# Mixing phase: router logits derived from the projected second norm, with a shorter, fully unrolled tile pipeline

A Trainium2 kernel in raw Bass, reviewed for correctness before it was run.

## The reference

~~~python
import numpy as np
import jax
import jax.numpy as jnp
def _softmax(x, axis=-1):
    return jax.nn.softmax(x, axis=axis)
def _gelu(x):
    return jax.nn.gelu(x, approximate=True)
def _silu(x):
    return jax.nn.silu(x)
def _sigmoid(x):
    return jax.nn.sigmoid(x)
def _layernorm(x, axis=-1, eps=1e-05):
    m = jnp.mean(x, axis=axis, keepdims=True)
    v = jnp.var(x, axis=axis, keepdims=True)
    return (x - m) / jnp.sqrt(v + eps)
def _scatter_add(tgt, idx, src, axis=0):
    return tgt.at[idx].add(src)
def _segment_sum(src, seg, n):
    return jax.ops.segment_sum(src, seg, n)
kernel_name = 'mk_perceiver_d1_seqx_r4_c825d0'
def setup_inputs(seed: int=0):
    np.random.seed(seed)
    _w = jnp.asarray
    def _rec_inputs():
        import jax
        import jax.numpy as jnp
        _rk = jax.random.key(seed)
        x = 7.22e-05 + 1 * jax.random.normal(jax.random.fold_in(_rk, 1), (32, 32, 1024), jnp.float32)
        _lenS = 32 - jax.random.randint(jax.random.fold_in(_rk, 7), (32,), 0, max(1, 32 // 4) + 1, jnp.int32)
        _lenS2 = 257 - jax.random.randint(jax.random.fold_in(_rk, 8), (32,), 0, max(1, 257 // 4) + 1, jnp.int32)
        _ctx_4096P = jax.random.normal(jax.random.fold_in(_rk, 11), (32, 16, 1024), jnp.float32)
        _ctx_4096c = jax.random.dirichlet(jax.random.fold_in(_rk, 511), 0.3 * jnp.ones((16,), jnp.float32), (32, 257))
        _ctx_4096t = jnp.einsum('bsk,bkd->bsd', _ctx_4096c, _ctx_4096P)
        _ctx_4096t = _ctx_4096t * jax.lax.rsqrt(jnp.mean(jnp.square(_ctx_4096t)) + 1e-12) * 0.953939
        ctx_4096 = 4.13588e-05 + 0.999923 * (_ctx_4096t + 0.3 * jax.random.normal(jax.random.fold_in(_rk, 611), (32, 257, 1024), jnp.float32))
        return (x, ctx_4096)
    x, ctx_4096 = _rec_inputs()
    def _L0_xattn_setup():
        import jax, jax.numpy as jnp
        import numpy as np
        DIM = 1024
        NUM_HEADS = 32
        NUM_KV_HEADS = 8
        HEAD_DIM = DIM // NUM_HEADS
        KV_DIM = DIM // (NUM_HEADS // NUM_KV_HEADS)
        B, S = (1, 512)
        key = jax.random.key(seed)
        ks = jax.random.split(key, 7)
        w_scale = DIM ** (-0.5)
        return {'query': jax.random.normal(ks[0], (B, S, DIM), jnp.float32), 'key': jax.random.normal(ks[1], (B, S, DIM), jnp.float32), 'value': jax.random.normal(ks[2], (B, S, DIM), jnp.float32), 'Wq': jax.random.normal(ks[3], (DIM, DIM), jnp.float32) * w_scale, 'Wk': jax.random.normal(ks[4], (DIM, KV_DIM), jnp.float32) * w_scale, 'Wv': jax.random.normal(ks[5], (DIM, KV_DIM), jnp.float32) * w_scale, 'Wo': jax.random.normal(ks[6], (DIM, DIM), jnp.float32) * w_scale}
    _L0_xattn_all = _L0_xattn_setup()
    _L0_xattn_in = {k: v for k, v in _L0_xattn_all.items() if k in ('Wq', 'Wk', 'Wv', 'Wo')}
    del _L0_xattn_all
    def _L0_attn_setup():
        import jax, jax.numpy as jnp
        import numpy as np
        B, C, L = (32, 128, 1024)
        key = jax.random.key(seed)
        k1, = jax.random.split(key, 1)
        minibatch = jax.random.normal(k1, (B, C, L), dtype=jnp.float32)
        eta = jnp.zeros((1,), dtype=jnp.float32)
        return {'minibatch': minibatch, 'eta': eta}
    _L0_attn_all = _L0_attn_setup()
    _L0_attn_in = {k: v for k, v in _L0_attn_all.items() if k in ('eta',)}
    del _L0_attn_all
    def _L0_ffn_setup():
        import jax, jax.numpy as jnp
        import numpy as np
        TOP_K = 2
        key = jax.random.key(seed)
        k1, k2, k3 = jax.random.split(key, 3)
        B, S, H, O, E = (2048, 1, 1024, 1024, 8)
        x = jax.random.normal(k1, (B, S, H), dtype=jnp.float32)
        gate_w = jax.random.normal(k2, (H, E), dtype=jnp.float32) * 0.02
        expert_w = jax.random.normal(k3, (E, H, O), dtype=jnp.float32) * 0.02
        return {'x': x, 'gate_w': gate_w, 'expert_w': expert_w}
    _L0_ffn_all = _L0_ffn_setup()
    _L0_ffn_in = {k: v for k, v in _L0_ffn_all.items() if k in ('gate_w', 'expert_w')}
    del _L0_ffn_all
    return {'x': x, 'ctx_4096': ctx_4096, 'L0_xattn_Wq': _L0_xattn_in['Wq'], 'L0_xattn_Wk': _L0_xattn_in['Wk'], 'L0_xattn_Wv': _L0_xattn_in['Wv'], 'L0_xattn_Wo': _L0_xattn_in['Wo'], 'L0_attn_eta': _L0_attn_in['eta'], 'L0_ffn_gate_w': _L0_ffn_in['gate_w'], 'L0_ffn_expert_w': _L0_ffn_in['expert_w']}
def reference(x, ctx_4096, L0_xattn_Wq, L0_xattn_Wk, L0_xattn_Wv, L0_xattn_Wo, L0_attn_eta, L0_ffn_gate_w, L0_ffn_expert_w):
    import jax
    import jax.numpy as jnp
    def _L0_xattn_ref(query, key, value, Wq, Wk, Wv, Wo):
        import jax, jax.numpy as jnp
        import numpy as np
        DIM = 1024
        NUM_HEADS = 32
        NUM_KV_HEADS = 8
        HEAD_DIM = DIM // NUM_HEADS
        KV_DIM = DIM // (NUM_HEADS // NUM_KV_HEADS)
        B, S = (1, 512)
        b, sq, _ = query.shape
        _, sk, _ = key.shape
        rep = NUM_HEADS // NUM_KV_HEADS
        q = (query @ Wq).reshape(b, sq, NUM_HEADS, HEAD_DIM).transpose(0, 2, 1, 3)
        k = (key @ Wk).reshape(b, sk, NUM_KV_HEADS, HEAD_DIM).transpose(0, 2, 1, 3)
        v = (value @ Wv).reshape(b, sk, NUM_KV_HEADS, HEAD_DIM).transpose(0, 2, 1, 3)
        k = jnp.repeat(k, rep, axis=1)
        v = jnp.repeat(v, rep, axis=1)
        scale = HEAD_DIM ** (-0.5)
        scores = jnp.einsum('bhqd,bhkd->bhqk', q, k) * scale
        probs = jax.nn.softmax(scores, axis=-1)
        out = jnp.einsum('bhqk,bhkd->bhqd', probs, v)
        out = out.transpose(0, 2, 1, 3).reshape(b, sq, DIM)
        return out @ Wo
    def _L0_attn_ref(minibatch, eta):
        import jax, jax.numpy as jnp
        import numpy as np
        B, C, L = (32, 128, 1024)
        logits = jnp.einsum('bcl,bdl->bcd', minibatch, minibatch)
        logits_new = jnp.max(logits, axis=-1, keepdims=True) - logits
        probs = jax.nn.softmax(logits_new, axis=-1)
        read = jnp.einsum('bcd,bdl->bcl', probs, minibatch)
        return eta * read + minibatch
    def _L0_ffn_ref(x, gate_w, expert_w):
        import jax, jax.numpy as jnp
        import numpy as np
        TOP_K = 2
        E = gate_w.shape[-1]
        logits = jnp.einsum('bsh,he->bse', x, gate_w)
        topv, topi = jax.lax.top_k(logits, TOP_K)
        w = jax.nn.softmax(topv, axis=-1)
        onehot = jax.nn.one_hot(topi, E, dtype=x.dtype)
        w_e = jnp.einsum('bske,bsk->bse', onehot, w)
        out = jnp.einsum('bsh,eho,bse->bso', x, expert_w, w_e)
        return out
    x = x + _L0_xattn_ref(_layernorm(x, axis=-1), ctx_4096, ctx_4096, L0_xattn_Wq, L0_xattn_Wk, L0_xattn_Wv, L0_xattn_Wo)
    x = x + _L0_attn_ref(_layernorm(x, axis=-1), L0_attn_eta)
    x = x + _L0_ffn_ref(_layernorm(x, axis=-1), L0_ffn_gate_w, L0_ffn_expert_w)
    return x
_drawn_inputs = setup_inputs
def setup_inputs(seed=0):
    import zlib
    import numpy as np
    out = dict(_drawn_inputs(seed))
    spreads = {}
    factors = {}
    for name, (base, spread) in spreads.items():
        noise = np.random.default_rng([zlib.crc32(name.encode()), seed]).standard_normal(out[name].shape)
        drawn = base * np.exp(spread * noise) if base else spread * noise
        out[name] = jnp.asarray(drawn.astype(out[name].dtype))
    for name, factor in factors.items():
        out[name] = (out[name] * factor).astype(out[name].dtype)
    return out
~~~

## The kernel before

This version passed the check below.

Parts that the change does not touch are left out, as marked.

~~~python
from contextlib import ExitStack
import concourse.bass as bass
from concourse import mybir
ALU = mybir.AluOpType
ACT = mybir.ActivationFunctionType
AXX = mybir.AxisListType.X
F32 = mybir.dt.float32
F32R = mybir.dt.float32r
U32 = mybir.dt.uint32
I32 = mybir.dt.int32
P = 128
B = 32
SQ = 32
SK = 257
D = 1024
KC = D // P
NH, NG, DH = 32, 8, 32
REP = NH // NG
KV = NG * DH
NT = B * SQ // P
BT = P // SQ
SCALE = DH ** -0.5
EPS = 1e-5
E = 8
SKP = SK + 1
PASSES = ((0, 0), (0, 1), (1, 0))
SLOT = KC * D
SLOT_BYTES = 4 * SLOT
HIGH0, HIGH1, LOW0, LOW1, STAGE = (i * SLOT_BYTES for i in range(5))
class Shared:
    def __init__(self, nc, ctx):
        sb = lambda *a: ctx.enter_context(nc.sbuf_tensor(*a))
        sem = lambda n: ctx.enter_context(nc.semaphore(n))
# ... lines 34 to 44 left out
        self.banks = [ctx.enter_context(nc.psum_tensor(f"bank{i}", [P, 512], F32)) for i in range(8)]
# ... lines 46 to 51 left out
def pipelined(eng, n, step, head=1, tail=1):
# ... lines 53 to 59 left out
    for t in range(head + 2 * pairs, n):
        step(t, t % 2)
def wait_apart(eng, sem, value, passed):
    eng.wait_ge(sem, value)
    if not known(value):
        eng.sem_inc(passed, 1)
def known(t):
    return isinstance(t, int)
class Norm:
    def __init__(self, nc, ctx, name):
        self.stats = ctx.enter_context(nc.sbuf_tensor(name + "_stats", [P, 2, 6], F32))
        self.mean_var = ctx.enter_context(nc.sbuf_tensor(name + "_mean_var", [P, 2], F32))
        self.rstd = ctx.enter_context(nc.sbuf_tensor(name + "_rstd", [P, 1], F32))
        self.var_eps = ctx.enter_context(nc.sbuf_tensor(name + "_var_eps", [P, 1], F32))
        self.minus_half = ctx.enter_context(nc.sbuf_tensor(name + "_minus_half", [P, 1], F32))
        self.eps_added = ctx.enter_context(nc.semaphore(name + "_eps_added"))
        self.passed = ctx.enter_context(nc.semaphore(name + "_passed"))
        self.stats_ready = ctx.enter_context(nc.semaphore(name + "_stats_ready"))
        self.var_ready = ctx.enter_context(nc.semaphore(name + "_var_ready"))
        self.rstd_ready = ctx.enter_context(nc.semaphore(name + "_rstd_ready"))
    def on_vector(self, dve, t, out, src):
        for h in range(2):
            dve.bn_stats(self.stats[:, h, :], src[:, h * 512:(h + 1) * 512]).then_inc(self.stats_ready, 1)
        wait_apart(dve, self.stats_ready, 2 * t + 2, self.passed)
        dve.bn_aggr(self.mean_var[:, :], self.stats[:, :, :].rearrange("p a b -> p (a b)")).then_inc(self.var_ready, 1)
        dve.wait_ge(self.rstd_ready, t + 1)
        return dve.tensor_scalar(out, src, self.mean_var[:, 0:1], self.rstd[:, 0:1], ALU.subtract, ALU.mult)
    def start_gpsimd(self, pool):
        pool.memset(self.minus_half[:, :], -0.5).then_inc(self.eps_added, 1)
        pool.wait_ge(self.eps_added, 1)
    def on_gpsimd(self, pool, t):
        wait_apart(pool, self.var_ready, t + 1, self.passed)
        pool.tensor_scalar(self.var_eps[:, :], self.mean_var[:, 1:2], EPS, None, ALU.add).then_inc(self.eps_added, 1)
        pool.wait_ge(self.eps_added, t + 2)
        pool.tensor_tensor(self.rstd[:, :], self.var_eps[:, :], self.minus_half[:, :], ALU.pow).then_inc(self.rstd_ready, 1)
class LayerNorm:
    def __init__(self, nc, ctx, name):
        self.stats = ctx.enter_context(nc.sbuf_tensor(name + "_stats", [P, 2, 2, 6], F32))
        self.mean_var = ctx.enter_context(nc.sbuf_tensor(name + "_mean_var", [P, 2, 2], F32))
        self.rstd = ctx.enter_context(nc.sbuf_tensor(name + "_rstd", [P, 2], F32))
        self.var_eps = ctx.enter_context(nc.sbuf_tensor(name + "_var_eps", [P, 2], F32))
        self.minus_half = ctx.enter_context(nc.sbuf_tensor(name + "_minus_half", [P, 1], F32))
        self.eps_added = ctx.enter_context(nc.semaphore(name + "_eps_added"))
        self.stats_ready = ctx.enter_context(nc.semaphore(name + "_stats_ready"))
        self.var_ready = ctx.enter_context(nc.semaphore(name + "_var_ready"))
        self.rstd_ready = ctx.enter_context(nc.semaphore(name + "_rstd_ready"))
# ... lines 106 to 113 left out
    def normalize(self, dve, t, out, src):
        par = t % 2
        dve.wait_ge(self.rstd_ready, t + 1)
        return dve.tensor_scalar(out, src, self.mean_var[:, par, 0:1], self.rstd[:, par:par + 1], ALU.subtract, ALU.mult)
    def start_gpsimd(self, pool):
        pool.memset(self.minus_half[:, :], -0.5).then_inc(self.eps_added, 1)
        pool.wait_ge(self.eps_added, 1)
    def on_gpsimd(self, pool, t):
        par = t % 2
        pool.wait_ge(self.var_ready, t + 1)
        pool.tensor_scalar(self.var_eps[:, par:par + 1], self.mean_var[:, par, 1:2], EPS, None, ALU.add).then_inc(self.eps_added, 1)
        pool.wait_ge(self.eps_added, t + 2)
        pool.tensor_tensor(self.rstd[:, par:par + 1], self.var_eps[:, par:par + 1], self.minus_half[:, :], ALU.pow).then_inc(self.rstd_ready, 1)
GT = 256
NQ = B * SQ // GT
GB = GT // SQ
UNITS = KC // 2
# ... lines 131 to 137 left out
TURNED_BY_SCALAR = (1, 4, 7)
def attend(nc, sh, x, wq, wk, wv, wo, context, q_dram, k_dram, vlast_dram):
    with ExitStack() as ctx:
        sb = lambda *a: ctx.enter_context(nc.sbuf_tensor(*a))
        sem = lambda n: ctx.enter_context(nc.semaphore(n))
# ... lines 143 to 145 left out
        KB = 1024
# ... lines 147 to 205 left out
        STEPS = B + 2
        def stage(b):
            return b < B, b + 1 < B, 1 <= b <= B, 2 <= b <= B + 1
        def copies_before(a, i):
            return 9 * a + i
        def copy_turned(eng, copy, a, i):
            if a >= 1:
                eng.wait_ge(pv_done, a)
            eng.wait_ge(turned, NG * a + i + 1)
            copy(pT[:, i, :], turn_ps).then_inc(turn_copied, 1)
        block = ctx.enter_context(nc.Block())
# ... lines 217 to 279 left out
        def _(pool):
# ... lines 281 to 296 left out
            for part in range(2):
                pool.memset(kT[part][:, :, :, SK:SKP].bitcast(F32), 0.0).then_inc(pads_ready, 1)
            pool.wait_ge(xT_done, 2 * NT)
            pool.wait_ge(kl_l_ready, 1)
            def load_qcat(b):
# ... lines 302 to 329 left out
        def _(act):
# ... lines 331 to 347 left out
            def q_high(g, *units):
                if g >= 2:
                    act.wait_ge(q_stored[g % 2], 32 * (g // 2))
                for u in units:
                    act.wait_ge(q_done, UNITS * g + u + 1)
                    act.activation(qs[g % 2][0][:, :, 2 * u:2 * u + 2, :].rearrange("p b m q -> p m b q"),
                                   q_ps(UNITS * g + u)[:, :].rearrange("p (m b q) -> p m b q", m=2, q=SQ), ACT.Copy, scale=SCALE).then_inc(q_h_ready, 1)
            def context_high(b, m):
                if b >= 2:
# ... lines 357 to 431 left out
        def _(dve):
# ... lines 433 to 454 left out
            def q_low(g, *units):
                if g >= 2:
                    dve.wait_ge(q_stored[g % 2], 32 * (g // 2))
                for u in units:
                    dve.wait_ge(q_h_ready, UNITS * g + u + 1)
                    for m in range(2):
                        dve.scalar_tensor_tensor(out=qs[g % 2][1][:, :, 2 * u + m, :],
                                                 in0=q_ps(UNITS * g + u)[:, m * GT:(m + 1) * GT].rearrange("p (b q) -> p b q", q=SQ),
                                                 scalar=SCALE, in1=qs[g % 2][0][:, :, 2 * u + m, :].bitcast(F32),
                                                 op0=ALU.mult, op1=ALU.subtract).then_inc(q_l_ready, 1)
            def context_low(b, m):
                dve.wait_ge(cT_h_ready, 4 * b + m + 1)
# ... lines 467 to 521 left out
            def normalize(a, i):
                dve.wait_ge(exp_done, NG * a + i + 1)
                dve.reciprocal(rsums[:, i:i + 1], sums[:, a % 2, i:i + 1]).then_inc(rsum_ready, 1)
                dve.wait_ge(rsum_ready, NG * a + i + 1)
                dve.tensor_scalar(prob[:, a % 2, i, 0:SK], prob[:, a % 2, i, 0:SK], rsums[:, i:i + 1], None, ALU.mult).then_inc(prob_ready, 1)
            for b in range(STEPS):
                project, next_one, heads, rest = stage(b)
                par = b % 2
                for s in range(NG):
                    if heads:
                        dve.wait_ge(s_done, NG * (b - 1) + s + 1)
                        dve.reduce_max(nmax[:, 1 - par, s:s + 1], s_ps[s % 2][:, 0:SK], AXX, negate=True).then_inc(max_done, 1)
                    if next_one and s in (2, 4, 6):
                        context_low(b + 1, s // 2)
# ... lines 536 to 559 left out
        def _(pe):
# ... lines 561 to 673 left out
            pe.wait_ge(cl_loaded, 16)
            pe.wait_ge(xT_l_ready, 2 * NT)
            for k in range(KC):
                o = pe.transpose(xT_ps[0][:, k * B:(k + 1) * B], cl[:, k * P:(k + 1) * P], ident[0:B, 0:B])
# ... lines 678 to 698 left out
            for b in range(STEPS):
                project_on, next_one, heads, rest = stage(b)
                for s in range(NG):
                    if heads:
# ... lines 703 to 707 left out
                        pe.matmul(s_ps[s % 2][:, 0:SKP], qcat[:, (b - 1) % 2, cat_index(s), :], kcat[:, (b - 1) % 2, cat_index(s), :],
                                  start=True, stop=True).then_inc(s_done, 1)
                    project(b, s, True)
                    if s == 2 and rest:
# ... lines 712 to 723 left out
MT = 2 * NT + E - 1
AHEAD = 3
COLS = MT + AHEAD
ROWS = (E - 1) * B * SQ + (COLS - E + 1) * P
# ... lines 728 to 731 left out
def mixing(nc, sh, x, eta, gate, expert_w, out, n_dram, slot_dram):
    with ExitStack() as ctx:
        sb = lambda *a: ctx.enter_context(nc.sbuf_tensor(*a))
        sem = lambda n: ctx.enter_context(nc.semaphore(n))
# ... lines 736 to 738 left out
        first_experts = [[sh.w[part][:, e * SLOT:(e + 1) * SLOT].rearrange("p (c n) -> p c n", n=D) for part in range(2)]
                         for e in range(2)]
        ot = [sb("ot_h", [P, 2, KC, P], F32R), sb("ot_l", [P, 2, KC, P], F32R)]
        x_in, x2 = sh.at("x_in2", STAGE, [P, 2, D]), sh.at("x2", STAGE + 8 * D, [P, 2, D])
        y = sb("y", [P, 2, D], F32)
        yT = sb("yT", [P, D], F32)
        x3 = sb("x3", [P, 2, D], F32)
        n = sb("n", [P, 2, D], F32)
        x3z = n
        nT = sb("nT", [P, D], F32)
        gate_sb = sb("gate_sb", [P, KC, E], F32)
        eta_sb = sb("eta_sb", [P, 1], F32)
        low = sb("low", [P, 1], F32)
        prob = sb("prob2", [P, SQ], F32)
        psum_row = sb("psum_row", [P, 1], F32)
        scale = sb("scale", [P, 2, 1], F32)
        probT = sb("probT", [P, P], F32)
        logits = sb("logits", [P, E], F32)
        top = sb("top", [P, E], F32)
# ... lines 758 to 790 left out
        x_loaded = [sem("x2_loaded0"), sem("x2_loaded1")]
        small_loaded, slots_cleared = sem("small_loaded"), sem("slots_cleared")
        consts = sem("consts")
        ot_h_ready, ot_l_ready, xo_done, x2_ready, y_ready = sem("ot_h_ready"), sem("ot_l_ready"), sem("xo_done"), sem("x2_ready"), sem("y_ready")
        t_done, t_copied, g_done, low_ready, prob_ready, probT_ready = (
            sem("t_done"), sem("t_copied"), sem("g_done"), sem("low_ready"), sem("prob_ready"), sem("probT_ready"))
        psr_ready, scale_ready, r_done, z_ready, x3_ready, n_ready = (
            sem("psr_ready"), sem("scale_ready"), sem("r_done"), sem("z_ready"), sem("x3_ready"), sem("n_ready"))
        x3_stored = [sem("x3_stored0"), sem("x3_stored1")]
        gate_done, route, gap_ready, egap_ready, both_ready, rank_done, rows_ready = (
            sem("gate_done"), sem("route"), sem("gap_ready"), sem("egap_ready"), sem("both_ready"),
            sem("rank_done"), sem("rows_ready"))
        scattered, counted, plan, passed = sem("scattered"), sem("counted"), sem("plan"), sem("passed2")
        N_STEPS = NT + 3
        def steps(eng, step):
            pipelined(eng, N_STEPS, step, head=3, tail=4)
        def on(t, lag):
            return not known(t) or 0 <= t - lag < NT
        block = ctx.enter_context(nc.Block())
        def halves(n):
            return [(n // 2, n % 2 * KC // 2 + c) for c in range(KC // 2)] if 0 <= n < 4 else []
        def turned_before(t):
            if known(t):
                return sum((0 <= s - 1 < NT) + (0 <= s - 2 < NT) for s in range(t))
            return 2 * t - 3
        @block.sync
        def _(sp):
            def load_x(t, par):
                sp.dma_start(x_in[:, par, :], x[bass.ts(t, P), :]).then_inc(x_loaded[par], 16)
            load_x(0, 0)
            load_x(1, 1)
            sp.dma_start(gate_sb[:, :, :], gate.rearrange("(c p) e -> p c e", p=P)).then_inc(small_loaded, 16)
            sp.dma_start(eta_sb[:, :], eta.rearrange("(a b) -> a b", a=1).to_broadcast([P, 1])).then_inc(small_loaded, 16)
            sp.wait_ge(consts, 10)
            sp.dma_start(slot_dram.rearrange("(p n) o -> p (n o)", p=P), no_tokens[:, :]).then_inc(slots_cleared, 16)
            def step(t, par):
                if not known(t) or 1 <= t < NT - 1:
                    sp.wait_ge(x2_ready, 2 * t)
                    load_x(t + 1, 1 - par)
                if known(t) and t in (2, NT):
                    e = int(t == NT)
                    if e == 1:
                        sp.wait_ge(xo_done, 2 * NT)
                    for c in range(KC):
                        sp.dma_start(raw[e][:, c, :], expert_w[e, c * P:(c + 1) * P, :]).then_inc(chunk_loaded[c], 16)
                if on(t, 2):
                    sp.wait_ge(n_ready, t - 1)
                    sp.dma_start(n_dram[bass.ds((t - 2) * P, P), :], n[:, par, :]).then_inc(x3_stored[par], 16)
                    sp.dma_start(out[bass.ds((t - 2) * P, P), :], x3[:, par, :]).then_inc(x3_stored[par], 16)
            steps(sp, step)
            for par in range(2):
                sp.wait_ge(x3_stored[par], 32 * NT // 2)
        @block.gpsimd
        def _(pool):
            pool.memset(probT[:, :], 0.0).then_inc(consts, 1)
            pool.memset(ones[:, :], 1.0).then_inc(consts, 1)
            pool.memset(before[:, :], 0.0).then_inc(consts, 1)
            pool.iota(no_tokens[:, :], [[1, 2 * ROWS // P]], base=B * SQ, channel_multiplier=2 * ROWS // P).then_inc(consts, 1)
            pool.memset(zero8[:, :], 0.0).then_inc(consts, 1)
            pool.iota(expert_iota[:, :], [[1, E]], base=0, channel_multiplier=0, allow_small_or_imprecise_dtypes=True).then_inc(consts, 1)
            pool.iota(region[:, :], [[B * SQ, E]], base=0, channel_multiplier=0, allow_small_or_imprecise_dtypes=True).then_inc(consts, 1)
            pool.iota(entries[:, :].rearrange("p (t k c) -> p t k c", k=2, c=2)[:, :, :, 0], [[P, NT], [0, 2]], base=0,
                      channel_multiplier=1).then_inc(consts, 1)
            pool.iota(steps128[:, :, :], [[0, E], [P, NT]], base=0, channel_multiplier=0, allow_small_or_imprecise_dtypes=True).then_inc(consts, 1)
            pool.iota(tile_iota[:, :], [[1, COLS]], base=0, channel_multiplier=0, allow_small_or_imprecise_dtypes=True).then_inc(consts, 1)
            pool.wait_ge(consts, 10)
            pool.affine_select(out=earlier[:, :], in_=ones[:, :], compare_op=ALU.is_gt, fill=0.0, base=0,
                               pattern=[[1, P]], channel_multiplier=-1).then_inc(consts, 1)
            norm2.start_gpsimd(pool)
            norm3.start_gpsimd(pool)
            pool.wait_ge(slots_cleared, 16)
            def step(t, par):
                if on(t, 1):
                    norm2.on_gpsimd(pool, t - 1)
                if on(t, 2):
                    for h in range(2):
                        pool.wait_ge(z_ready, 2 * (t - 2) + h + 1)
                        if h == 0 and (not known(t) or t >= 4):
                            pool.wait_ge(x3_stored[par], (t - 2 - par) * 16)
                        pool.tensor_tensor(x3[:, par, h * 512:(h + 1) * 512], x2[:, par, h * 512:(h + 1) * 512],
                                           x3z[:, par, h * 512:(h + 1) * 512], ALU.add).then_inc(x3_ready, 1)
                    norm3.on_gpsimd(pool, t - 2)
                if on(t, 3):
                    wait_apart(pool, rows_ready, t - 2, passed)
                    for c in range(2):
                        pool.indirect_dma_start(slot_dram, bass.IndirectOffsetOnAxis(ap=slot_of(t - 3, c), axis=0),
                                                entry_of(t - 3, c), None).then_inc(scattered, 16)
            def slot_of(t, c):
                return slot[:, bass.ds(2 * t + c, 1)]
            def entry_of(t, c):
                return entries[:, bass.ds(4 * t + 2 * c, 2)]
            for t in range(N_STEPS):
                step(t, t % 2)
            pool.wait_ge(scattered, 16 * 2 * NT)
            pool.dma_start(sh.idx[:, 0, :], slot_dram[0:P, :]).then_inc(sh.idx_loaded, 16)
            pool.wait_ge(x2_ready, 2 * NT)
            for par in range(2):
                pool.wait_ge(x3_stored[par], 32 * NT // 2)
            pool.wait_ge(sh.idx_loaded, 16)
            pool.indirect_dma_start(sh.xg[:, 0, :], None, n_dram, bass.IndirectOffsetOnAxis(ap=sh.idx[:, 0, 0:1], axis=0),
                                    bounds_check=B * SQ - 1, oob_is_err=False).then_inc(sh.xg_loaded, 16)
        @block.scalar
        def _(act):
            def ot_high(t, par):
                if not known(t) or t >= 2:
                    act.wait_ge(xo_done, 2 * t - 2)
                act.activation(ot[0][:, par, :, :], oT[:, :, bass.ds(t * P, P)], ACT.Copy).then_inc(ot_h_ready, 1)
            ot_high(0, 0)
            def copy_turned(dst, number):
                for h in range(2):
                    act.wait_ge(t_done, 2 * number + h + 1)
                    act.activation(dst[:, h * 512:(h + 1) * 512], t_ps[h][:, :], ACT.Copy).then_inc(t_copied, 1)
            def step(t, par):
                if on(t, -1) and on(t, 0):
                    ot_high(t + 1, 1 - par)
                if on(t, 1):
                    if not known(t) or t >= 2:
                        act.wait_ge(g_done, t - 1)
                    copy_turned(yT, turned_before(t))
                if on(t, 2):
                    if not known(t) or t >= 3:
                        act.wait_ge(gate_done, t - 2)
                    copy_turned(nT, turned_before(t) + (1 if on(t, 1) else 0))
                if on(t, 3):
                    act.wait_ge(gap_ready, t - 2)
                    act.activation(egap[:, :], gap[:, :], ACT.Exp).then_inc(egap_ready, 1)
                if on(t, 1):
                    act.wait_ge(low_ready, t)
                    act.activation(prob[:, :], g_ps[:, 0:SQ], ACT.Exp, bias=low[:, 0:1], scale=-1.0,
                                   accum_out=psum_row[:, :]).then_inc(prob_ready, 1)
                for e, c in halves(t - (NT - 1)) if known(t) else ():
                    act.wait_ge(ot_l_ready, NT)
                    act.wait_ge(chunk_loaded[c], 48 + 16 * e)
                    act.activation(first_experts[e][0][:, c, :], raw[e][:, c, :], ACT.Copy).then_inc(w_h_ready, 1)
            steps(act, step)
        @block.vector
        def _(dve):
            def ot_low(t, par):
                dve.wait_ge(ot_h_ready, t + 1)
                dve.tensor_tensor(ot[1][:, par, :, :], oT[:, :, bass.ds(t * P, P)], ot[0][:, par, :, :].bitcast(F32), ALU.subtract).then_inc(ot_l_ready, 1)
            ot_low(0, 0)
            dve.wait_ge(consts, 11)
            dve.wait_ge(small_loaded, 32)
            def step(t, par):
                if on(t, 1):
# ... lines 936 to 938 left out
                    for h in range(2):
                        dve.wait_ge(xo_done, 2 * (t - 1) + h + 1)
                        dve.tensor_tensor(x2[:, 1 - par, h * 512:(h + 1) * 512], o_ps[h][:, :], x_in[:, 1 - par, h * 512:(h + 1) * 512], ALU.add).then_inc(x2_ready, 1)
                    dve.wait_ge(x2_ready, 2 * t)
                    norm2.on_vector(dve, t - 1, y[:, 1 - par, :], x2[:, 1 - par, :]).then_inc(y_ready, 1)
                if on(t, 2):
                    if not known(t) or t >= 4:
                        dve.wait_ge(x3_stored[par], (t - 2 - par) * 16)
                    wait_apart(dve, scale_ready, t - 1, passed)
                    for h in range(2):
                        dve.wait_ge(r_done, 2 * (t - 2) + h + 1)
                        dve.scalar_tensor_tensor(out=x3z[:, par, h * 512:(h + 1) * 512], in0=r_ps[h][:, :], scalar=scale[:, par, :],
                                                 in1=y[:, par, h * 512:(h + 1) * 512], op0=ALU.mult, op1=ALU.add).then_inc(z_ready, 1)
                if on(t, 3):
                    route_tile(t - 3)
                if on(t, 2):
                    dve.wait_ge(x3_ready, 2 * (t - 2) + 2)
                    norm3.on_vector(dve, t - 2, n[:, par, :], x3[:, par, :]).then_inc(n_ready, 1)
                if on(t, -1) and on(t, 0):
                    ot_low(t + 1, 1 - par)
                for e, c in halves(t - NT) if known(t) and t <= NT + 1 else ():
                    split_low(dve, sh, e, c)
                if on(t, 3):
                    rank_tile(t - 3)
                if on(t, 1):
                    dve.wait_ge(g_done, t)
                    dve.tensor_reduce(low[:, :], g_ps[:, 0:SQ], AXX, ALU.min).then_inc(low_ready, 1)
                    dve.wait_ge(prob_ready, t)
                    dve.reciprocal(scale[:, 1 - par, :], psum_row[:, :]).then_inc(psr_ready, 1)
                    if not known(t) or t >= 2:
                        dve.wait_ge(r_done, 2 * (t - 1))
                    for b in range(BT):
                        q = slice(b * SQ, (b + 1) * SQ)
                        o = dve.transpose(probT[q, q], prob[q, :])
                    o.then_inc(probT_ready, 1)
                    dve.wait_ge(psr_ready, t)
                    dve.tensor_scalar(scale[:, 1 - par, :], scale[:, 1 - par, :], eta_sb[:, 0:1], None, ALU.mult).then_inc(scale_ready, 1)
            def chain(o, count):
                o.then_inc(route, 1)
                wait_apart(dve, route, count, passed)
            def route_tile(t):
                c = 12 * t
                dve.wait_ge(gate_done, t + 1)
                chain(dve.tensor_copy(logits[:, :], e_ps[:, 0:E]), c + 1)
                chain(dve.max(top[:, :], logits[:, :]), c + 2)
                dve.tensor_tensor(gap[:, :], top[:, 1:2], top[:, 0:1], ALU.subtract).then_inc(gap_ready, 1)
                chain(dve.max_index(top_i[:, :], top[:, :], logits[:, :]), c + 3)
                chain(dve.tensor_copy(chosen_f[:, :], top_i[:, 0:2]), c + 4)
                for k in range(2):
                    chain(dve.tensor_scalar(hot[:, k, :], expert_iota[:, :], chosen_f[:, k:k + 1], None, ALU.is_equal), c + 5 + k)
                dve.tensor_tensor(both[:, :], hot[:, 0, :], hot[:, 1, :], ALU.add).then_inc(both_ready, 1)
            def rank_tile(t):
                c = 12 * t
                dve.wait_ge(egap_ready, t + 1)
                chain(dve.tensor_scalar(chosen_f[:, 0:1], egap[:, :], 1.0, None, ALU.add), c + 7)
                weight = [entries[:, bass.ds(4 * t + 2 * k + 1, 1)].bitcast(F32) for k in range(2)]
                chain(dve.reciprocal(weight[0], chosen_f[:, 0:1]), c + 8)
                dve.tensor_tensor(weight[1], egap[:, :], weight[0], ALU.mult)
                dve.wait_ge(rank_done, t + 1)
                chain(dve.tensor_tensor(ranked[:, :], e_ps[:, 64:64 + E], region[:, :], ALU.add), c + 9)
                dve.tensor_tensor(before[:, :], before[:, :], both[:, :], ALU.add)
                chain(dve.tensor_tensor(row[:, :, :], hot[:, :, :], ranked[:, :].unsqueeze(1).to_broadcast([P, 2, E]), ALU.mult), c + 10)
# ... lines 1001 to 1044 left out
        def _(pe):
            def product(t, par, unit):
                h = unit // 4
                if unit == 0:
# ... lines 1049 to 1055 left out
                if unit % 4 == 3:
                    o.then_inc(xo_done, 1)
            def turn(src, number):
                for k in range(KC):
                    if k % 4 == 0 and (not known(number) or number >= 1):
                        pe.wait_ge(t_copied, 2 * (number - 1) + k // 4 + 1)
                    o = pe.transpose(t_ps[k // 4][:, k % 4 * P:(k % 4 + 1) * P], src[:, k * P:(k + 1) * P], ident[:, :])
                    if k % 4 == 3:
                        o.then_inc(t_done, 1)
            def step(t, par):
                if known(t) and t == 1:
                    pe.wait_ge(consts, 11)
                    pe.wait_ge(small_loaded, 32)
                for unit in range(KC):
                    if unit == 7 and on(t, 3):
                        pe.wait_ge(both_ready, t - 2)
                        pe.matmul(e_ps[:, 64:64 + E], earlier[:, :], both[:, :], start=True, stop=False)
                        pe.matmul(e_ps[:, 64:64 + E], ones[:, :], before[:, :], start=False, stop=True).then_inc(rank_done, 1)
                    if unit == 2 and on(t, 2):
                        pe.wait_ge(probT_ready, t - 1)
                        for h in range(2):
                            if not known(t) or t >= 3:
                                pe.wait_ge(z_ready, 2 * (t - 3) + h + 1)
                            pe.matmul(r_ps[h][:, :], probT[:, :], y[:, par, h * 512:(h + 1) * 512], start=True, stop=True).then_inc(r_done, 1)
                    if unit == 4 and on(t, 1):
                        pe.wait_ge(y_ready, t)
                        turn(y[:, 1 - par, :], turned_before(t))
                    if unit == 6 and on(t, 2):
                        pe.wait_ge(n_ready, t - 1)
                        turn(n[:, par, :], turned_before(t) + (1 if on(t, 1) else 0))
                    if unit == 6 and on(t, 1):
                        pe.wait_ge(t_copied, 2 * turned_before(t) + 2)
                        if not known(t) or t >= 2:
                            pe.wait_ge(prob_ready, t - 1)
                        for k in range(KC):
                            for b in range(BT):
                                rows = yT[:, k * P + b * SQ:k * P + (b + 1) * SQ]
                                o = pe.matmul(g_ps[b * SQ:(b + 1) * SQ, 0:SQ], rows, rows, start=(k == 0), stop=(k == KC - 1), skip_group_check=True)
                        o.then_inc(g_done, 1)
                    if on(t, 0):
                        product(t, par, unit)
                if on(t, 2):
                    pe.wait_ge(t_copied, 2 * (turned_before(t) + (1 if on(t, 1) else 0)) + 2)
                    if not known(t) or t >= 3:
                        pe.wait_ge(rows_ready, t - 2)
                    for k in range(KC):
                        o = pe.matmul(e_ps[:, 0:E], nT[:, k * P:(k + 1) * P], gate_sb[:, k, :], start=(k == 0), stop=(k == KC - 1))
                    o.then_inc(gate_done, 1)
            steps(pe, step)
            pe.wait_ge(rows_ready, NT)
            pe.matmul(e_ps[:, 0:E], ones[:, :], before[:, :], start=True, stop=True).then_inc(counted, 1)
def experts(nc, sh, expert_w, n_dram, slot_dram, out):
    with ExitStack() as ctx:
        sb = lambda *a: ctx.enter_context(nc.sbuf_tensor(*a))
        sem = lambda n: ctx.enter_context(nc.semaphore(n))
        ident, banks, w, tiles, chunk_loaded, w_h_ready, w_l_ready = (
            sh.ident, sh.banks, sh.w, sh.tiles, sh.chunk_loaded, sh.w_h_ready, sh.w_l_ready)
# ... lines 1113 to 1121 left out
        passed = sem("passed3")
        def entry(eng, i, what, most):
            return eng.value_load(tiles[0:1, what, bass.ds(i, 1)], min_val=0, max_val=most)
        def steps(eng, step):
            def step_if_used(i, par):
                if known(i) and i < E:
# ... lines 1128 to 1134 left out
        def _(sp):
            def load_chunk(e, c):
                sp.dma_start(raw[:, c, :], expert_w[bass.ds(e, 1), c * P:(c + 1) * P, :].rearrange("o p n -> p (o n)")).then_inc(chunk_loaded[c], 16)
            sp.wait_ge(xg_loaded, 32)
            for c in range(KC):
# ... lines 1140 to 1147 left out
        def _(pool):
# ... lines 1149 to 1154 left out
            def gather(i, par):
                wait_apart(pool, idx_loaded, 16 * i + 16, passed)
                pool.indirect_dma_start(xg[:, par, :], None, n_dram, bass.IndirectOffsetOnAxis(ap=idx[:, par, 0:1], axis=0),
                                        bounds_check=B * SQ - 1, oob_is_err=False).then_inc(xg_loaded, 16)
# ... lines 1159 to 1163 left out
            pool.wait_ge(xg_loaded, 32)
            def step(i, par):
                pool.wait_ge(gT_done, 2 * i + 2)
                gather(i + 2, par)
                if not known(i) or i >= 1:
                    wait_apart(pool, written, 16 * i, passed)
                wait_apart(pool, idx_out_loaded, 16 * i + 16, passed)
                pool.indirect_dma_start(acc[:, par, :], None, out, bass.IndirectOffsetOnAxis(ap=idx_out[:, par, 0:1], axis=0),
                                        bounds_check=B * SQ - 1, oob_is_err=False).then_inc(acc_loaded, 16)
                load_idx(idx_out, i + 1, 1 - par).then_inc(idx_out_loaded, 16)
                pool.wait_ge(xg_loaded, 16 * i + 48)
                load_idx(idx, i + 3, 1 - par).then_inc(idx_loaded, 16)
                wait_apart(pool, acc_ready, 2 * i + 2, passed)
                pool.indirect_dma_start(out, bass.IndirectOffsetOnAxis(ap=idx_out[:, par, 0:1], axis=0), acc[:, par, :], None,
                                        bounds_check=B * SQ - 1, oob_is_err=False).then_inc(written, 16)
# ... lines 1179 to 1184 left out
        def _(act):
# ... lines 1186 to 1191 left out
            def split_high(e, slot, half):
                for c in range(half * KC // 2, (half + 1) * KC // 2):
                    act.wait_ge(chunk_loaded[c], 16 * e + 48)
                    act.activation(w[0][:, bass.ds(slot + c * D, D)], raw[:, c, :], ACT.Copy).then_inc(w_h_ready, 1)
            rows_high(0, 0)
            def step(i, par):
                e = entry(act, i, 0, E - 1)
                for half, what in ((1, 5), (0, 2), (1, 6)):
# ... lines 1200 to 1208 left out
        def _(dve):
# ... lines 1210 to 1214 left out
            def split_lows(e, slot, half):
                for c in range(half * KC // 2, (half + 1) * KC // 2):
                    dve.wait_ge(w_h_ready, KC * e + c + 1)
                    dve.tensor_tensor(w[1][:, bass.ds(slot + c * D, D)], raw[:, c, :],
                                      w[0][:, bass.ds(slot + c * D, D)].bitcast(F32), ALU.subtract).then_inc(w_l_ready, 1)
            rows_low(0, 0)
            def step(i, par):
                e = entry(dve, i, 0, E - 1)
                for half, what in ((1, 5), (0, 2), (1, 6)):
# ... lines 1224 to 1229 left out
                    with dve.If(flag > 0):
                        split_lows(e + 1, (e + 1) % 2 * SLOT, half)
                wait_apart(dve, acc_loaded, 16 * i + 16, passed)
                for h in range(2):
                    wait_apart(dve, y_done, 2 * i + h + 1, passed)
                    cols = slice(h * 512, (h + 1) * 512)
                    dve.scalar_tensor_tensor(out=acc[:, par, cols], in0=y_ps[par][h][:, :], scalar=idx_out[:, par, 1:2].bitcast(F32),
                                             in1=acc[:, par, cols], op0=ALU.mult, op1=ALU.add).then_inc(acc_ready, 1)
            steps(dve, step)
        @block.tensor
        def _(pe):
            def turn(i, par):
                pe.wait_ge(xg_loaded, 16 * i + 16)
                for k in range(KC):
# ... lines 1244 to 1248 left out
            turn(0, 0)
            def step(i, par):
                e = entry(pe, i, 0, E - 1)
                slot = pe.snap(e % 2 * SLOT, min_val=0, max_val=SLOT)
# ... lines 1253 to 1268 left out
def program(nc, x, context, wq, wk, wv, wo, eta, gate, expert_w, out):
    scratch = lambda name, shape, dt: nc.dram_tensor(name, shape, dt, kind="Internal").ap()
# ... lines 1271 to 1280 left out
def kernel(**inputs):
# ... lines 1282 to 1298 left out
    args = [nc.dram_tensor(f"in_{k}", a.shape, mybir.dt.from_np(a.dtype), kind="ExternalInput").ap() for k, a in arrays.items()]
    out = nc.dram_tensor("out_x", (B * SQ, D), F32, kind="ExternalOutput").ap()
# ... lines 1301 to 1304 left out
~~~

## The change

The router's logits are taken by linearity instead of from a transposed third norm. `y @ gate` is computed beside the Gram matrix from `yT`, mixed through `probT`, and combined as `(std + 1) * gated + scale * mixed`. The third norm's `rstd` enters only as the scale of the gap's Exp, because a positive factor does not change the ranking. This removes the `nT` transposes and copies, brings routing one step earlier (`N_STEPS = NT + 2`), and lets the short pipeline be written out with known trip numbers.

~~~diff
--- before.py
+++ after.py
@@ -744,9 +744,11 @@
         yT = sb("yT", [P, D], F32)
         x3 = sb("x3", [P, 2, D], F32)
         n = sb("n", [P, 2, D], F32)
         x3z = n
-        nT = sb("nT", [P, D], F32)
+        gated = sb("gated", [P, 2, E], F32)
+        mixed_gated = sb("mixed_gated", [P, E], F32)
+        std_plus_one = sb("std_plus_one", [P, 2, 1], F32)
         gate_sb = sb("gate_sb", [P, KC, E], F32)
         eta_sb = sb("eta_sb", [P, 1], F32)
         low = sb("low", [P, 1], F32)
         prob = sb("prob2", [P, SQ], F32)
@@ -796,24 +798,21 @@
             sem("t_done"), sem("t_copied"), sem("g_done"), sem("low_ready"), sem("prob_ready"), sem("probT_ready"))
         psr_ready, scale_ready, r_done, z_ready, x3_ready, n_ready = (
             sem("psr_ready"), sem("scale_ready"), sem("r_done"), sem("z_ready"), sem("x3_ready"), sem("n_ready"))
         x3_stored = [sem("x3_stored0"), sem("x3_stored1")]
-        gate_done, route, gap_ready, egap_ready, both_ready, rank_done, rows_ready = (
-            sem("gate_done"), sem("route"), sem("gap_ready"), sem("egap_ready"), sem("both_ready"),
+        std_ready, gated_ready, mixed_gate_done, route, gap_ready, egap_ready, both_ready, rank_done, rows_ready = (
+            sem("std_ready"), sem("gated_ready"), sem("mixed_gate_done"), sem("route"), sem("gap_ready"), sem("egap_ready"), sem("both_ready"),
             sem("rank_done"), sem("rows_ready"))
         scattered, counted, plan, passed = sem("scattered"), sem("counted"), sem("plan"), sem("passed2")
-        N_STEPS = NT + 3
+        N_STEPS = NT + 2
         def steps(eng, step):
-            pipelined(eng, N_STEPS, step, head=3, tail=4)
+            for t in range(N_STEPS):
+                step(t, t % 2)
         def on(t, lag):
             return not known(t) or 0 <= t - lag < NT
         block = ctx.enter_context(nc.Block())
         def halves(n):
             return [(n // 2, n % 2 * KC // 2 + c) for c in range(KC // 2)] if 0 <= n < 4 else []
-        def turned_before(t):
-            if known(t):
-                return sum((0 <= s - 1 < NT) + (0 <= s - 2 < NT) for s in range(t))
-            return 2 * t - 3
         @block.sync
         def _(sp):
             def load_x(t, par):
                 sp.dma_start(x_in[:, par, :], x[bass.ts(t, P), :]).then_inc(x_loaded[par], 16)
@@ -861,27 +860,31 @@
             pool.wait_ge(slots_cleared, 16)
             def step(t, par):
                 if on(t, 1):
                     norm2.on_gpsimd(pool, t - 1)
+                    if t >= 3:
+                        pool.wait_ge(rows_ready, t - 2)
+                    pool.wait_ge(norm2.rstd_ready, t)
+                    pool.tensor_tensor(std_plus_one[:, 1 - par, :], norm2.var_eps[:, :], norm2.rstd[:, :], ALU.mult).then_inc(std_ready, 1)
+                    pool.wait_ge(std_ready, 2 * t - 1)
+                    pool.tensor_scalar(std_plus_one[:, 1 - par, :], std_plus_one[:, 1 - par, :], 1.0, None, ALU.add).then_inc(std_ready, 1)
                 if on(t, 2):
                     for h in range(2):
                         pool.wait_ge(z_ready, 2 * (t - 2) + h + 1)
                         if h == 0 and (not known(t) or t >= 4):
                             pool.wait_ge(x3_stored[par], (t - 2 - par) * 16)
                         pool.tensor_tensor(x3[:, par, h * 512:(h + 1) * 512], x2[:, par, h * 512:(h + 1) * 512],
                                            x3z[:, par, h * 512:(h + 1) * 512], ALU.add).then_inc(x3_ready, 1)
                     norm3.on_gpsimd(pool, t - 2)
-                if on(t, 3):
-                    wait_apart(pool, rows_ready, t - 2, passed)
+                    pool.wait_ge(rows_ready, t - 1)
                     for c in range(2):
-                        pool.indirect_dma_start(slot_dram, bass.IndirectOffsetOnAxis(ap=slot_of(t - 3, c), axis=0),
-                                                entry_of(t - 3, c), None).then_inc(scattered, 16)
+                        pool.indirect_dma_start(slot_dram, bass.IndirectOffsetOnAxis(ap=slot_of(t - 2, c), axis=0),
+                                                entry_of(t - 2, c), None).then_inc(scattered, 16)
             def slot_of(t, c):
                 return slot[:, bass.ds(2 * t + c, 1)]
             def entry_of(t, c):
                 return entries[:, bass.ds(4 * t + 2 * c, 2)]
-            for t in range(N_STEPS):
-                step(t, t % 2)
+            steps(pool, step)
             pool.wait_ge(scattered, 16 * 2 * NT)
             pool.dma_start(sh.idx[:, 0, :], slot_dram[0:P, :]).then_inc(sh.idx_loaded, 16)
             pool.wait_ge(x2_ready, 2 * NT)
             for par in range(2):
@@ -905,21 +908,18 @@
                     ot_high(t + 1, 1 - par)
                 if on(t, 1):
                     if not known(t) or t >= 2:
                         act.wait_ge(g_done, t - 1)
-                    copy_turned(yT, turned_before(t))
+                    copy_turned(yT, t - 1)
                 if on(t, 2):
-                    if not known(t) or t >= 3:
-                        act.wait_ge(gate_done, t - 2)
-                    copy_turned(nT, turned_before(t) + (1 if on(t, 1) else 0))
-                if on(t, 3):
-                    act.wait_ge(gap_ready, t - 2)
-                    act.activation(egap[:, :], gap[:, :], ACT.Exp).then_inc(egap_ready, 1)
+                    act.wait_ge(gap_ready, t - 1)
+                    act.wait_ge(norm3.rstd_ready, t - 1)
+                    act.activation(egap[:, :], gap[:, :], ACT.Exp, scale=norm3.rstd[:, 0:1]).then_inc(egap_ready, 1)
                 if on(t, 1):
                     act.wait_ge(low_ready, t)
                     act.activation(prob[:, :], g_ps[:, 0:SQ], ACT.Exp, bias=low[:, 0:1], scale=-1.0,
                                    accum_out=psum_row[:, :]).then_inc(prob_ready, 1)
-                for e, c in halves(t - (NT - 1)) if known(t) else ():
+                for e, c in halves(t - (NT - 1)) + (halves(3) if t == N_STEPS - 1 else []):
                     act.wait_ge(ot_l_ready, NT)
                     act.wait_ge(chunk_loaded[c], 48 + 16 * e)
                     act.activation(first_experts[e][0][:, c, :], raw[e][:, c, :], ACT.Copy).then_inc(w_h_ready, 1)
             steps(act, step)
@@ -948,22 +948,22 @@
                     for h in range(2):
                         dve.wait_ge(r_done, 2 * (t - 2) + h + 1)
                         dve.scalar_tensor_tensor(out=x3z[:, par, h * 512:(h + 1) * 512], in0=r_ps[h][:, :], scalar=scale[:, par, :],
                                                  in1=y[:, par, h * 512:(h + 1) * 512], op0=ALU.mult, op1=ALU.add).then_inc(z_ready, 1)
-                if on(t, 3):
-                    route_tile(t - 3)
                 if on(t, 2):
+                    route_tile(t - 2, par)
                     dve.wait_ge(x3_ready, 2 * (t - 2) + 2)
                     norm3.on_vector(dve, t - 2, n[:, par, :], x3[:, par, :]).then_inc(n_ready, 1)
                 if on(t, -1) and on(t, 0):
                     ot_low(t + 1, 1 - par)
                 for e, c in halves(t - NT) if known(t) and t <= NT + 1 else ():
                     split_low(dve, sh, e, c)
-                if on(t, 3):
-                    rank_tile(t - 3)
+                if on(t, 2):
+                    rank_tile(t - 2)
                 if on(t, 1):
                     dve.wait_ge(g_done, t)
                     dve.tensor_reduce(low[:, :], g_ps[:, 0:SQ], AXX, ALU.min).then_inc(low_ready, 1)
+                    dve.tensor_copy(gated[:, 1 - par, :], g_ps[:, 64:64 + E]).then_inc(gated_ready, 1)
                     dve.wait_ge(prob_ready, t)
                     dve.reciprocal(scale[:, 1 - par, :], psum_row[:, :]).then_inc(psr_ready, 1)
                     if not known(t) or t >= 2:
                         dve.wait_ge(r_done, 2 * (t - 1))
@@ -975,21 +975,25 @@
                     dve.tensor_scalar(scale[:, 1 - par, :], scale[:, 1 - par, :], eta_sb[:, 0:1], None, ALU.mult).then_inc(scale_ready, 1)
             def chain(o, count):
                 o.then_inc(route, 1)
                 wait_apart(dve, route, count, passed)
-            def route_tile(t):
-                c = 12 * t
-                dve.wait_ge(gate_done, t + 1)
-                chain(dve.tensor_copy(logits[:, :], e_ps[:, 0:E]), c + 1)
+            def route_tile(t, par):
+                c = 13 * t
+                dve.wait_ge(mixed_gate_done, t + 1)
+                chain(dve.tensor_scalar(mixed_gated[:, :], e_ps[:, 0:E], scale[:, par, :], None, ALU.mult), c + 1)
+                dve.wait_ge(std_ready, 2 * t + 2)
+                chain(dve.scalar_tensor_tensor(out=logits[:, :], in0=gated[:, par, :], scalar=std_plus_one[:, par, :],
+                                               in1=mixed_gated[:, :], op0=ALU.mult, op1=ALU.add), c + 2)
+                c += 1
                 chain(dve.max(top[:, :], logits[:, :]), c + 2)
                 dve.tensor_tensor(gap[:, :], top[:, 1:2], top[:, 0:1], ALU.subtract).then_inc(gap_ready, 1)
                 chain(dve.max_index(top_i[:, :], top[:, :], logits[:, :]), c + 3)
                 chain(dve.tensor_copy(chosen_f[:, :], top_i[:, 0:2]), c + 4)
                 for k in range(2):
                     chain(dve.tensor_scalar(hot[:, k, :], expert_iota[:, :], chosen_f[:, k:k + 1], None, ALU.is_equal), c + 5 + k)
                 dve.tensor_tensor(both[:, :], hot[:, 0, :], hot[:, 1, :], ALU.add).then_inc(both_ready, 1)
             def rank_tile(t):
-                c = 12 * t
+                c = 13 * t + 1
                 dve.wait_ge(egap_ready, t + 1)
                 chain(dve.tensor_scalar(chosen_f[:, 0:1], egap[:, :], 1.0, None, ALU.add), c + 7)
                 weight = [entries[:, bass.ds(4 * t + 2 * k + 1, 1)].bitcast(F32) for k in range(2)]
                 chain(dve.reciprocal(weight[0], chosen_f[:, 0:1]), c + 8)
@@ -1066,42 +1070,39 @@
                 if known(t) and t == 1:
                     pe.wait_ge(consts, 11)
                     pe.wait_ge(small_loaded, 32)
                 for unit in range(KC):
-                    if unit == 7 and on(t, 3):
-                        pe.wait_ge(both_ready, t - 2)
+                    if unit == 5 and on(t, 2):
+                        pe.wait_ge(both_ready, t - 1)
                         pe.matmul(e_ps[:, 64:64 + E], earlier[:, :], both[:, :], start=True, stop=False)
                         pe.matmul(e_ps[:, 64:64 + E], ones[:, :], before[:, :], start=False, stop=True).then_inc(rank_done, 1)
                     if unit == 2 and on(t, 2):
                         pe.wait_ge(probT_ready, t - 1)
                         for h in range(2):
                             if not known(t) or t >= 3:
                                 pe.wait_ge(z_ready, 2 * (t - 3) + h + 1)
                             pe.matmul(r_ps[h][:, :], probT[:, :], y[:, par, h * 512:(h + 1) * 512], start=True, stop=True).then_inc(r_done, 1)
+                        pe.wait_ge(gated_ready, t - 1)
+                        if t >= 3:
+                            pe.wait_ge(rows_ready, t - 2)
+                        pe.matmul(e_ps[:, 0:E], probT[:, :], gated[:, par, :], start=True, stop=True).then_inc(mixed_gate_done, 1)
                     if unit == 4 and on(t, 1):
                         pe.wait_ge(y_ready, t)
-                        turn(y[:, 1 - par, :], turned_before(t))
-                    if unit == 6 and on(t, 2):
-                        pe.wait_ge(n_ready, t - 1)
-                        turn(n[:, par, :], turned_before(t) + (1 if on(t, 1) else 0))
+                        turn(y[:, 1 - par, :], t - 1)
                     if unit == 6 and on(t, 1):
-                        pe.wait_ge(t_copied, 2 * turned_before(t) + 2)
-                        if not known(t) or t >= 2:
+                        pe.wait_ge(t_copied, 2 * t)
+                        if t >= 2:
                             pe.wait_ge(prob_ready, t - 1)
+                            pe.wait_ge(gated_ready, t - 1)
+                        for k in range(KC):
+                            pe.matmul(g_ps[:, 64:64 + E], yT[:, k * P:(k + 1) * P], gate_sb[:, k, :], start=(k == 0), stop=(k == KC - 1))
                         for k in range(KC):
                             for b in range(BT):
                                 rows = yT[:, k * P + b * SQ:k * P + (b + 1) * SQ]
                                 o = pe.matmul(g_ps[b * SQ:(b + 1) * SQ, 0:SQ], rows, rows, start=(k == 0), stop=(k == KC - 1), skip_group_check=True)
                         o.then_inc(g_done, 1)
                     if on(t, 0):
                         product(t, par, unit)
-                if on(t, 2):
-                    pe.wait_ge(t_copied, 2 * (turned_before(t) + (1 if on(t, 1) else 0)) + 2)
-                    if not known(t) or t >= 3:
-                        pe.wait_ge(rows_ready, t - 2)
-                    for k in range(KC):
-                        o = pe.matmul(e_ps[:, 0:E], nT[:, k * P:(k + 1) * P], gate_sb[:, k, :], start=(k == 0), stop=(k == KC - 1))
-                    o.then_inc(gate_done, 1)
             steps(pe, step)
             pe.wait_ge(rows_ready, NT)
             pe.matmul(e_ps[:, 0:E], ones[:, :], before[:, :], start=True, stop=True).then_inc(counted, 1)
 def experts(nc, sh, expert_w, n_dram, slot_dram, out):
~~~

## The check

The check is the build for the chip, then a run in the instruction-level simulator with its race detector on. The run must end, and the outputs must be finite and agree with the reference within bounds. The ways it can end:

A. it passes
B. a data race: two accesses to the same memory (SBUF, PSUM or DRAM) that nothing orders, a PSUM bank conflict among them
C. a semaphore race: a wait that different increments can meet, or an increment or clear that is not ordered with a wait and can change what the wait sees
D. deadlock or hang: instructions wait on each other for ever, whether the build finds the cycle, the simulator stops, or the run times out
E. NaN or inf turns up in an output or on the way
F. wrong values: finite, but they differ from the reference by more than the check allows
G. a read of memory that was never written or still holds another tile's data, or an access out of bounds
H. the build refuses the kernel: no space, an operand or instruction that the hardware rules do not allow, or a check of the builder such as low-precision accumulation
I. the chip stops the program with an error

## The review, before the run

**Algebra.** `x2 - mean = y * std` with `std = var_eps * rstd`, and both `y` and `read` have mean zero up to rounding. So `(x3 - mean3) @ G = (std + 1) * gated + scale * (prob @ gated)`. Multiplying by `rstd3 > 0` keeps the top two, and `scale=norm3.rstd[:, 0:1]` restores the gap inside Exp. Only a near tie could flip, as before.

**Counts.**
- `route`: one more chained operation, 13 per tile. `route_tile` reaches 13t+7 and `rank_tile` starts from 13t+1, so its first wait is 13t+8. Its left-out tail is relative to `c` and ends at 13t+13.
- `std_ready`: two per tile. Pool waits 2t-1 between its pair; Vector waits 2(t-2)+2, reached in Pool's step t-1.
- `t_done`/`t_copied`: two per tile; PE waits `2 * t`, and `turn(y, t-1)` waits for the previous copies.
- `scattered`: 8 tiles times 2, which meets `16 * 2 * NT`.
- `w_h_ready`: Scalar takes halves 0 and 1 in steps 7 and 8, then 2 and 3 in step 9, 16 in all.

**Deadlock.** In step t, PE unit 2 needs `probT_ready` and `gated_ready` from Vector's step t-1. Vector's route then gives `both_ready` for unit 5. Scalar's Exp needs `norm3.rstd_ready`, which Pool gives before it blocks on `rows_ready, t-1`. Step 9 has no products or turns, and every wait in it is fed. No cycle found.

**Reuse.**
- `gated[par]`: PE's read is covered by Vector's wait on `mixed_gate_done`; Vector's own read is chained.
- `probT`: the added matmul reads it after the `r_done` increments, but Vector has passed `mixed_gate_done` before the next transposes.
- `std_plus_one`: the slot is rewritten only after `rows_ready, t-2`.
- `norm3.rstd`: the next write follows `var_ready`, which follows Vector's wait on `egap_ready`.
- `norm2.var_eps`: Pool waits on `std_ready` before the next tile's write.
- `yT`: `g_done` sits on the last Gram matmul, after the gate matmuls in PE order.
- `e_ps`: the mixed read precedes `both_ready`; the rank read precedes `rows_ready`, which unit 2 waits for.

**PSUM written-bits.** The gate group in `g_ps[:, 64:64 + E]` finishes before the Gram groups start. Their `start` clears bits and leaves the data. The four Gram groups lie in separate quadrants, as before.

**Least trusted place.** `g_ps` now holds two results, and two engines read them. Vector issues:

`dve.tensor_reduce(low[:, :], g_ps[:, 0:SQ], AXX, ALU.min).then_inc(low_ready, 1)`
`dve.tensor_copy(gated[:, 1 - par, :], g_ps[:, 64:64 + E]).then_inc(gated_ready, 1)`

and only then waits for `prob_ready`. Scalar starts on `act.wait_ge(low_ready, t)` and reads `g_ps[:, 0:SQ]` for `prob`. The reduction's increment therefore releases Scalar at the moment Vector goes on to its copy. Neither waits for the other: Scalar does not wait for `gated_ready`, and the copy precedes Vector's wait for `prob_ready`.

The columns differ, but bank and all four quadrants are the same, in each of the eight tiles. The Trainium skill ("PSUM — Partial Sum Buffer") counts a Scalar read against a Vector read of one bank and quadrant as a collision, disjoint columns included. Before the change Vector had nothing to read from `g_ps` between `low` and `prob_ready`, so the pair is new. PE's waits on `prob_ready` and `gated_ready` protect only the next write.

No line closes this. If the detector treats only pairs with a write as conflicts, the version should pass. Moving the copy below `dve.wait_ge(prob_ready, t)` would order the two.

**Build.** The added operands are ordinary: `[P, 1]` fp32 scalars and at most one PSUM input per Vector instruction. Removing `nT` frees more SBUF than the new tiles take.

Chances: A 40%, B 47%, C 1%, D 2%, E 1%, F 4%, G 1%, H 3%, I 1%.

Forecast: B

## The result

The version failed with a data race.

~~~text
PsumBankConflict: PSUM bank conflict (core 0): Activation READ(bank6) and the earlier DVE READ(bank6) both use PSUM bank 6, partitions 0-31, and nothing orders them: the earlier instruction is DVE instruction #1205 and engine Activation is only synchronized with DVE instructions through #1204. Two engines may not access one 2048-byte PSUM bank within the same 32-partition quadrant at the same time, reads included and whether or not their bytes overlap (here partitions 0-127 on DVE and 0-127 on Activation): the bank is one single-ported RAM per partition and the hardware does not arbitrate. On trn2 the NEFF runs to completion and NRT reports TRAINIUM_NC_ERROR_TYPE_PSUM_COLLISION (NRT_EXEC_COMPLETED_WITH_ERR, code 1004), a colliding read can return corrupted data and a colliding Activation or DVE write is mostly dropped; measured for every pairing of a PE write, an Activation read or write and a DVE read or write in one block, clean across quadrants and across banks. Order the two with a semaphore wait, or put them on different banks. (neuron-cc's scheduler fences such pairs, in a pass concourse does not run; Tile serializes the accesses to each PSUM bank.)
Prior Instruction I-12976 : DVE TensorCopy out=[dt.float32@gated_set:[[16, 128], [1, 8]]] in=[dt.float32@bank6_set+64:[[512, 128], [1, 8]]]  update:S[gated_ready]++1
Current Instruction I-12820 : ACT Activation wait:S[low_ready]>=1 out=[dt.float32@prob2_set:[[32, 128], [1, 32]], dt.float32@psum_row_set:[[1, 128], [1, 1]]] in=[dt.float32@bank6_set:[[512, 128], [1, 32]], dt.float32@low_set:[[1, 128], [1, 1]], -1, 0] func=ActivationFunctionType.Exp  update:S[prob_ready]++1
Prior Instruction Traceback:
  File 
~~~

## The repair

A later version passed the same check. Against the failing version:

~~~diff
--- before.py
+++ after.py
@@ -955,20 +955,21 @@
                     norm3.on_vector(dve, t - 2, n[:, par, :], x3[:, par, :]).then_inc(n_ready, 1)
                 if on(t, -1) and on(t, 0):
                     ot_low(t + 1, 1 - par)
                 for e, c in halves(t - NT) if known(t) and t <= NT + 1 else ():
                     split_low(dve, sh, e, c)
                 if on(t, 2):
                     rank_tile(t - 2)
                 if on(t, 1):
                     dve.wait_ge(g_done, t)
+                    dve.tensor_copy(gated[:, 1 - par, :], g_ps[:, 64:64 + E]).then_inc(gated_ready, 1)
+                    dve.wait_ge(gated_ready, t)
                     dve.tensor_reduce(low[:, :], g_ps[:, 0:SQ], AXX, ALU.min).then_inc(low_ready, 1)
-                    dve.tensor_copy(gated[:, 1 - par, :], g_ps[:, 64:64 + E]).then_inc(gated_ready, 1)
                     dve.wait_ge(prob_ready, t)
                     dve.reciprocal(scale[:, 1 - par, :], psum_row[:, :]).then_inc(psr_ready, 1)
                     if not known(t) or t >= 2:
                         dve.wait_ge(r_done, 2 * (t - 1))
                     for b in range(BT):
                         q = slice(b * SQ, (b + 1) * SQ)
                         o = dve.transpose(probT[q, q], prob[q, :])
                     o.then_inc(probT_ready, 1)
                     dve.wait_ge(psr_ready, t)
~~~

## Why

**The fault.** The change puts a second result into the bank behind `g_ps`. PE writes the gate product to `g_ps[:, 64:64 + E]` and the Gram matrix to `g_ps[:, 0:SQ]`. Vector then reads both, in this order:

`dve.tensor_reduce(low[:, :], g_ps[:, 0:SQ], AXX, ALU.min).then_inc(low_ready, 1)`
`dve.tensor_copy(gated[:, 1 - par, :], g_ps[:, 64:64 + E]).then_inc(gated_ready, 1)`

Scalar reads the same bank after

`act.wait_ge(low_ready, t)`

with the Exp whose input is `g_ps[:, 0:SQ]`. The increment it waits for is on the reduction, so the copy comes after the last Vector instruction that Scalar is known to follow.

In the other direction nothing holds the copy back either. Vector's next wait, `dve.wait_ge(prob_ready, t)`, stands below the copy. The copy and the Exp may therefore run at the same time.

**How the message follows.** The prior instruction is the DVE `TensorCopy` from `bank6_set+64`, 8 elements on each of 128 partitions, which is `g_ps[:, 64:64 + E]`. The current one is the Activation with `wait:S[low_ready]>=1`, 32 columns of the same bank. Scalar waits for `low_ready` at value `t` under `on(t, 1)`, so the value 1 puts it in step t = 1, the first that contains this pair.

The tool numbers the copy #1205 and says Activation is synchronized only through #1204. That fits the reduction written directly before the copy. The columns do not overlap, but the rule concerns bank and 32-partition quadrant, and both reads cover all four quadrants.

Before the change Vector read `g_ps` only in the reduction, before `low_ready`, among the lines printed. The copy is what made the pair.

**The repair.** Two edits work together. The copy moves above the reduction, and `dve.wait_ge(gated_ready, t)` is placed between them. `gated_ready` rises once per tile, so it stands at `t` when the copy of step `t` has completed. The reduction starts only after that, and its `low_ready` increment now implies that both Vector reads are over. Scalar's existing wait then covers both.

This is a cure, because the two accesses become ordered by a semaphore chain. It does not merely satisfy the check. The later consumers keep their order:
- PE's `pe.wait_ge(gated_ready, t - 1)` still sees one increment per tile.
- The next write of the bank still waits for `prob_ready` and `gated_ready`.

The repair contains nothing unrelated.

**What is not settled.** No run shows the swap without the new wait. The message speaks of DVE instructions "through #1204", which suggests that an increment covers earlier instructions of the same engine, but that is inference. Leaving the reduction first and moving the copy below `dve.wait_ge(prob_ready, t)` would order the pair the other way round; not run. A different PSUM bank for the gate product would take the pair off one bank instead; not run, and the printed lines do not show whether one is free.

The message shown names one conflict. By the loop, all eight tiles (`NT` = 32 · 32 / 128) contain the same pair.

## On a chip

It can do harm on a chip: the Trainium skill's page "PSUM — Partial Sum Buffer" reports that a Scalar read against a Vector read of one bank and quadrant, disjoint columns included, raises `PSUM_COLLISION` (status 1004) and can return wrong data to the readers. A damaged `gated` would feed wrong logits to the router, while a damaged but finite `prob` would largely be hidden because the `eta` that `setup_inputs` makes is zero. Whether the 8-element copy and the Exp really overlap in time on a chip is not shown by any run.

## The review in hindsight

The review forecast B and named the pair that the tool reported. The deciding step was to ask, for one bank with two readers, which instruction each increment stands on: "Scalar does not wait for `gated_ready`, and the copy precedes Vector's wait for `prob_ready`." It then set aside the disjoint columns and counted bank and quadrants.

One flaw is the hedge "If the detector treats only pairs with a write as conflicts, the version should pass", which left 40% on A. The skill page it had just used counts reads against reads, and the check's own list puts "a PSUM bank conflict" among the data races, so there was little ground for so large a share.

Its proposed fix, the copy below the `prob_ready` wait, differs from the repair that passed; it was not run. The other items it closed, among them the counts and the buffers used again, are consistent with the later version passing with those lines unchanged.

## What to carry to other kernels

When a change packs a second result into a PSUM bank that is already in use, list every engine that reads or writes the bank and check their order by bank and 32-partition quadrant, not by columns; two reads from different engines count. For each semaphore that releases another engine onto the bank, look at which instruction carries the increment: an access placed after it on the same engine is not covered. Check whether every access of the one engine has completed before that increment (the repair waits on the copy's own semaphore first), or whether the late access is held behind the completion of the other engine's access.
